# A change to a kernel

A Trainium2 kernel in raw Bass. Each change is traced through the code before it is run; then its result is given, and at the end why.

## The inputs

From the reference program:

~~~python
kernel_name = 'mk_lm_tower_d2_tok_ids512_r4_30dbb5'
~~~

The reference program's inputs, by name, type and shape:

~~~text
x: int32 [8, 500]
fside_BS_value: float32 [8, 500]
L0_tok_emb_table: float32 [15000, 128]
L0_tok_w_val: float32 [500, 128]
L0_tok_b_val: float32 [500, 128]
L0_tok_gamma_g: float32 [128]
L0_tok_beta_g: float32 [128]
L0_tok_gamma_v: float32 [128]
L0_tok_beta_v: float32 [128]
L0_attn_ln_gamma: float32 [128]
L0_attn_ln_beta: float32 [128]
L0_attn_Win: float32 [128, 128]
L0_attn_bin_: float32 [128]
L0_attn_Wout: float32 [128, 128]
L0_attn_bout: float32 [128]
L0_attn_Lambda_re: float32 [32, 64]
L0_attn_Lambda_im: float32 [32, 64]
L0_attn_Bmat: float32 [32, 64]
L0_attn_C_re: float32 [32, 64]
L0_attn_C_im: float32 [32, 64]
L0_attn_Dvec: float32 [32]
L0_ffn_Wr: float32 [128, 8]
L0_ffn_br: float32 [8]
L0_ffn_W1: float32 [8, 128, 512]
L0_ffn_b1: float32 [8, 512]
L0_ffn_W2: float32 [8, 512, 128]
L0_ffn_b2: float32 [8, 128]
L1_attn_Wq: float32 [128, 128]
L1_attn_bq: float32 [128]
L1_attn_Wk: float32 [128, 128]
L1_attn_bk: float32 [128]
L1_attn_Wv: float32 [128, 128]
L1_attn_bv: float32 [128]
L1_attn_Wo: float32 [128, 128]
L1_attn_bo: float32 [128]
L1_attn_samp_idx: int32 [2560]
L1_ffn_g1: float32 [128, 8]
L1_ffn_g2: float32 [8, 128, 8]
L1_ffn_W1: float32 [8, 8, 128, 256]
L1_ffn_b1: float32 [8, 8, 256]
L1_ffn_W2: float32 [8, 8, 256, 128]
L1_ffn_b2: float32 [8, 8, 128]
~~~

## The kernel

This version passes the check below. Parts that the changes do not touch are left out, as marked.

~~~python
from contextlib import ExitStack
import math
import concourse.bass as bass
from concourse import mybir
F32 = mybir.dt.float32
BF16 = mybir.dt.bfloat16
F16 = mybir.dt.float16
# ... lines 8 to 13 stand in the diff
D = 128
B, L = 8, 500
R = 125
J = L // R
NT = B * J
NC, NS, CS = 32, 64, 4
KA, KB = 16, 32
KROW = 1024
GM = L + (J - 1) * R
GROUPS = [(j, lo, hi) for j in range(J) for lo, hi in ((0, 3), (3, 6), (6, 8))]
# ... lines 24 to 27 left out
SPLIT = 5
class Ffn:
    def __init__(self, n, groups, experts, picks, hidden, wide, w1, b1, w2, b2):
        self.n, self.G, self.E, self.K = n, groups, groups * experts, picks
        self.HC = hidden // 128
        self.wide = wide
        self.names = w1, b1, w2, b2
        self.parts = [J * SPLIT, J * (B - SPLIT)] if n else [NT]
        self.part_blocks = [-(-t * R * picks // 128) for t in self.parts]
        self.blocks = sum(self.part_blocks)
        self.tiles = self.blocks + len(self.parts) * (self.E - 1)
        self.VE = len(self.parts) * self.E
        self.tab = self.tiles + 4 if n else self.tiles + 10
        self.turn_at = {self.turn_tile(n): n for n in range(2, self.blocks)}
        self.banks = self.E * NT // 512 or 1
        self.wcols = hidden + self.HC
        self.w1_at = 0 if n else W0_AT
        self.w2_at = self.w1_at + self.E * self.wcols
# ... lines 46 to 54 left out
U, RING = 4, 8
W0_AT = 24576
FFN = [Ffn(0, 1, 8, 2, 512, 8, "L0_ffn_W1", "L0_ffn_b1", "L0_ffn_W2", "L0_ffn_b2"),
       Ffn(1, 8, 8, 4, 256, 72, "L1_ffn_W1", "L1_ffn_b1", "L1_ffn_W2", "L1_ffn_b2")]
W2_EARLY = 16
A_AT = FFN[1].w2_at + W2_EARLY * 256
BIGC = FFN[1].w2_at + FFN[1].E * 256
TAB = FFN[1].tab
FIRST_TILES = FFN[1].part_blocks[0] + FFN[1].E - 1
# ... lines 64 to 68 left out
KEEP = {0: 32, 1: 67}
def ap(t, offset, dims):
    return bass.AP(tensor=t, offset=offset, ap=[list(d) for d in dims])
class Steps:
    def __init__(self, eng, sem):
        self.eng, self.sem, self.n = eng, sem, 0
    def did(self, instruction):
        self.n += 1
        instruction.then_inc(self.sem, 1)
        return self.n
    def then(self, instruction):
        self.did(instruction)
        self.settle()
    def settle(self):
        self.eng.wait_ge(self.sem, self.n)
def bank_plan():
# ... lines 85 to 95 left out
    for f in (0, 1):
# ... lines 97 to 99 left out
        plan += [(f"count{f}", 0, "dve")] + [(f"rank{f}", i, "dve") for i in range(FFN[f].banks)]
# ... lines 101 to 105 left out
        plan += [(f"holder{f}", i, "dve") for i in range(len(FFN[f].parts))] + pairs * f
# ... lines 107 to 114 left out
def tower_kernel(nc, a, out):
# ... lines 116 to 127 left out
    with ExitStack() as ctx:
# ... lines 129 to 133 left out
        def sb(name, shape, dt=F32):
            return ctx.enter_context(nc.sbuf_tensor(name, shape, dt))
        xrows = nc.dram_tensor("xrows", (R * NT, D), F32)
        results = [nc.dram_tensor(f"results{n}", (tiles * 128, D), F32)
                   for n, tiles in enumerate((FFN[0].tiles, FIRST_TILES, FFN[1].tiles - FIRST_TILES))]
# ... lines 139 to 142 left out
        big = sb("big", [128, BIGC])
        h = sb("h", [R, NT, D])
        wide = sb("wide", [128, 3 * NT * D])
# ... lines 146 to 151 left out
        cst = sb("cst", [128, 640])
        ident = cst[:, 0:128]
# ... lines 154 to 158 left out
        ids32 = early[0:NT, 0:R].bitcast(I32)
        ids32f = early[0:NT, 128:128 + R]
        val32 = early[0:NT, 256:256 + R]
        idsT = cst[:, 296:296 + NT].bitcast(I32)
        valT = cst[0:R, 264:264 + NT]
# ... lines 164 to 166 left out
        lnc = sb("lnc", [128, 4])
        rowv = aside[0:1, 9 * D:12 * D].rearrange("p (q d) -> p q d", q=3)
        ones = sb("ones", [128, 128])
        bnst = sb("bnst", [R, 2 * J, 6])
        mv = sb("mv", [R, NT, 2])
        rs = sb("rs", [R, NT])
        rs2 = sb("rs2", [R, NT])
        shift = sb("shift", [R, NT])
        bias3b = sb("bias3b", [3, 2 * D + 8], BF16)
        ssm5 = early[0:NC, 384:384 + 10 * NS].rearrange("c (q r n) -> c q r n", q=5, r=2)
        dskip = cst[0:KA, 232:232 + NC]
        sp5 = early[:, 1024:1024 + 5 * NC].rearrange("p (q c) -> p q c", q=5)
        cc = early[:, 1184:1184 + 2 * NC].rearrange("p (q c) -> p q c", q=2)
        alpha = sb("alpha", [128, 5])
        itI = cst[:, 136:136 + KA + KB].bitcast(I32)
        itF = cst[:, 184:184 + KA + KB]
# ... lines 183 to 195 left out
        ltri = sb("ltri", [128, 128], BF16)
        onesb = sb("onesb", [128, 128], BF16)
        tileno = sb("tileno", [128, TAB], F16)
        tileno_i = xbuf[:, 0:TAB].bitcast(I32)
        tokno = sb("tokno", [R, NT])
        holder = sb("holder", [128, HOLD], I32)
        ecolI = sb("ecolI", [128, 1], I32)
        ecol = sb("ecol", [128, 1])
        em8I = sb("em8I", [R, 8], I32)
        em8 = sb("em8", [R, 8])
# ... lines 206 to 216 stand in the diff
        begins0 = sb("begins", [R, 8])
        sofar0 = sb("sofar", [R, 8], BF16)
        ncol = sb("ncol", [128, 1])
        bbt = aside[0:R, 6 * D:7 * D]
        y = gw
        ys = xbuf[:, 0:8 * 512].rearrange("p (g t) -> p g t", g=8)
        wg = aside[:, 5 * D:6 * D]
        got = [zbuf[:, 2760 + D * n:2760 + D * n + D] for n in range(8)]
        def mask_views(f):
            c = FFN[f]
# ... lines 227 to 254 left out
        cT = cst[0:64, 128:128 + L]
        begins = [begins0[:, :], mask_views(1)["rest"][:, 0:128]]
        sofar = [sofar0[:, :], mask_views(1)["rest"][:, 128:192].bitcast(BF16)]
        over_at = W0_AT + 4 * FFN[1].E * NT // 2 + 256 + 512
        overs = [mask_views(0)["pick"][0:8, 0:FFN[0].tab // 2].bitcast(BF16), big[:, over_at:over_at + TAB // 2].bitcast(BF16)]
# ... lines 260 to 267 left out
        def slot_masks(f, g, part, engine):
            if f == 0:
                return {"dve": (0,), "pool": (1,), "act": (2, 3)}[engine]
# ... lines 271 to 273 left out
            return late[engine]
        def columns(c, part):
            if c.n == 0:
                return 0, HOLD
            first = sum(c.part_blocks[:part])
            return first, first + c.part_blocks[part]
        tail = big[:, A_AT:W0_AT]
        tail_at = 0
        def take(n, rows_=128):
# ... lines 283 to 285 left out
            assert tail_at <= W0_AT - A_AT
            return t
        uz = take(512)
        wqT, wkT, wvT, woT = (take(128) for _ in range(4))
# ... lines 290 to 303 left out
        batch_row, chosen = take(1, 64), take(1, 64).bitcast(I32)
# ... lines 305 to 322 left out
        PHASES = ((0, 6), (6, B))
# ... lines 324 to 332 left out
        class Ring:
            def __init__(self, c):
                o = 128 * KEEP[1] if c.n else NT * D
                def take(n, w):
                    nonlocal o
                    r = [wide[:, o + w * i:o + w * i + w] for i in range(n)]
                    o += n * w
                    assert o <= 3 * NT * D
                    return r
                self.blocks = wide[:, 0:128 * KEEP[c.n]]
                self.w1 = take(U, c.wcols)
                o = max(o, 2 * NT * D)
                self.rows, self.hid = take(RING, 128), take(2, 128 * c.HC)
                self.res = take(RING, 128)
                self.res2 = [wide[:, o - 256 * n:o - 256 * n + 256].rearrange("p (o d) -> p o d", o=2) for n in range(RING // 2, 0, -1)]
        block = ctx.enter_context(nc.Block())
# ... lines 349 to 355 left out
        def load_weights(eng, c):
            w1, b1, w2, _ = c.names
            g = "g e" if c.n else "e"
            src = a[w1].rearrange("g e d h -> (g e) d h") if c.n else a[w1]
            src2 = a[w2].rearrange("g e h d -> (g e) h d") if c.n else a[w2]
            w1v = big[:, c.w1_at:c.w1_at + c.E * c.wcols].rearrange("p (e w) -> p e w", e=c.E)
            w2v = big[:, c.w2_at:c.w2_at + c.E * c.HC * D].rearrange("p (e k d) -> p e k d", e=c.E, k=c.HC)
            hid = 128 * c.HC
            step = 8 if c.n else 4
            early = W2_EARLY if c.n else c.E
            for e in range(0, c.E, step):
                eng.dma_start(w1v[:, e:e + step, 0:hid], src[e:e + step].rearrange("e d h -> d e h")).then_inc(S(f"w{c.n}_ld"), 16)
                if e < early:
                    for i in range(e, e + step):
# ... lines 370 to 393 stand in the diff
        def earlier_rows(c, u):
            return 16 * len(range(u % RING, FFN[0].blocks, RING)) if c.n else 0
        def stored(c, tiles, u):
            return 16 * (len(range(u, tiles, RING)) + 1)
        def pick_of(n):
            b, i = n // 16, n % 16
            return i // J, J * b + i % J
        def store_rows(sp, c):
            sp.wait_ge(S(f"x{c.n + 1}_act"), B if c.n else B // 2)
# ... lines 403 to 406 left out
        def expert_dma(sp, c):
            p = f"f{c.n}_"
            if c.n:
                w2v = big[:, c.w2_at:c.w2_at + c.E * c.HC * D].rearrange("p (e k d) -> p e k d", e=c.E, k=c.HC)
                src2 = a[c.names[2]].rearrange("g e h d -> (g e) h d")
                sp.wait_ge(S("emptied_dve"), nth[at["outa", 1]])
                for i in range(W2_EARLY, c.E):
                    if i == (W0_AT - c.w2_at) // 256:
                        sp.wait_ge(S("f1_placed"), 1)
                    sp.dma_start(w2v[:, i], src2[i].rearrange("(k h) d -> h k d", k=c.HC)).then_inc(S("w1_late"), 16)
            ring = Ring(c)
# ... lines 418 to 421 left out
            def tiles(first_tile, count):
                for u in range(1, count, 2):
                    sp.wait_ge(S(p + "res_ready"), first_tile + (u + 3))
                    sp.dma_start(pair(first_tile // 2 + u // 2),
                                 ring.res2[u // 2]).then_inc(S(p + f"res_st{u - 1}"), 16)
            for i in range(c.tiles // RING):
                tiles(i * RING, RING)
            rest = c.tiles % RING
            tiles(c.tiles - rest, rest)
            for u in range(0, RING, 2):
                sp.wait_ge(S(p + f"res_st{u}"), 16 * (c.tiles // RING + (u < rest) + 1))
            sp.wait_ge(S(p + "w1_ready"), c.tiles + 5)
            sp.wait_ge(S(p + "hid_dve"), c.tiles + 3)
            sp.wait_ge(S(p + "hid_act"), c.tiles + 3)
            sp.sem_inc(S(p + "results_in"), 1)
        def expert_vector(dve, c, combine_pick):
            p, ring, v = f"f{c.n}_", Ring(c), nc.vector
            w1v = big[:, c.w1_at:c.w1_at + c.E * c.wcols]
            half = c.HC // 2
            hid = 128 * c.HC
            def stage(w1, u):
                v.tensor_copy(ring.w1[u % U], w1v[:, bass.ds(w1, c.wcols)]).then_inc(S(p + "w1_ready"), 1)
            def turn(n):
                kept = 128 * (n % KEEP[c.n])
                v.tensor_copy(ring.blocks[:, kept:kept + 128], ps[:, n % 2, 0:128]).then_inc(S(p + "blocks_in"), 1)
            def rectify(u):
                w = ring.w1[u % U]
                for k in range(half, c.HC):
                    last = v.tensor_scalar(ring.hid[u % 2][:, 128 * k:128 * k + 128], ps[:, 4 + u % 2, 128 * k:128 * k + 128],
                                           w[:, hid + k:hid + k + 1], 0.0, ALU.add, ALU.max)
                last.then_inc(S(p + "hid_dve"), 1)
# ... lines 453 to 471 stand in the diff
                        dve.wait_ge(S(p + "turned"), n + 1)
# ... lines 473 to 481 stand in the diff
            for i in range(0, c.tiles, RING):
                tiles(i, min(RING, c.tiles - i))
            words.free()
        def expert_scalar(act, c):
            p, ring, s = f"f{c.n}_", Ring(c), nc.scalar
            half, hid = c.HC // 2, 128 * c.HC
            def rectify(u):
                w = ring.w1[u % U]
                for k in range(half):
                    last = s.activation(ring.hid[u % 2][:, 128 * k:128 * k + 128], ps[:, 2 + u % 2, 128 * k:128 * k + 128],
# ... lines 492 to 495 left out
            for u in range(0, RING, 2):
# ... lines 497 to 500 left out
            def tiles(first_tile, count):
                for u in range(count):
                    act.wait_ge(S(p + "hid_filled"), first_tile + (u + 4))
                    rectify(u + 1)
                    act.wait_ge(S(p + "res_filled"), first_tile + (u + 3))
                    if u % 2 == 0:
                        act.wait_ge(S(p + f"res_st{u}"), first_tile * (16 // RING) + 16)
                    s.copy(ring.res[u], ps[:, 6 + u % 2, 0:D]).then_inc(S(p + "res_ready"), 1)
            for i in range(c.tiles // RING):
                tiles(i * RING, RING)
            tiles(c.tiles // RING * RING, c.tiles % RING)
        def expert_tensor(pe, c):
            p, ring, t = f"f{c.n}_", Ring(c), nc.tensor
            w2v = big[:, c.w2_at:c.w2_at + c.E * c.HC * D]
            def turn(u):
                t.transpose(ps[:, u % 2, 0:128], ring.rows[u % RING], ident).then_inc(S(p + "turned"), 1)
            def first(u, kept):
                turned = ring.blocks[:, bass.ds(kept, 128)]
                for k in range(c.HC):
                    last = t.matmul(ps[:, (2 if k < c.HC // 2 else 4) + u % 2, 128 * k:128 * k + 128], ring.w1[u % U][:, 128 * k:128 * k + 128],
                                    turned, start=True, stop=True)
                last.then_inc(S(p + "hid_filled"), 1)
            def second(w2, u):
                w = w2v[:, bass.ds(w2, c.HC * D)]
                for k in range(c.HC):
# ... lines 526 to 532 stand in the diff
            turn(0)
            pe.wait_ge(S("row_ld1"), 16 + earlier_rows(c, 1))
            turn(1)
            pe.wait_ge(S(p + "w1_ready"), 3)
            pe.wait_ge(S(p + "blocks_in"), 1)
            first(0, 0)
# ... lines 539 to 544 stand in the diff
                        pe.wait_ge(S(f"row_ld{n % RING}"), 16 * (n // RING) + 16 + earlier_rows(c, n))
                        pe.wait_ge(S(p + "blocks_in"), n - 1)
                        turn(n)
# ... lines 548 to 559 stand in the diff
        def attention_dma(sp):
            sp.wait_ge(S("emptied_dve"), nth[at["cntrow", 0]])
            every = stack[6 * DK:SROWS].rearrange("p w o h t -> p w (o h t)")
            sp.dma_start(every[:, 0, :].rearrange("p (n t) -> p n t", t=R),
                         onesb[0:1, 0:R].unsqueeze(1).broadcast_to([1, 2 * H * J, R])).then_inc(S("mask_in"), 16)
            sp.dma_start(every[:, 1, :].rearrange("p (n t) -> p n t", t=L),
                         maskrow.unsqueeze(1).broadcast_to([1, 2 * H, L])).then_inc(S("mask_in"), 16)
            def store_part(b, n, ready):
                sp.wait_ge(S(ready), b + 1)
                sp.dma_start(ap(parts_d, (b * 6 + n) * D * L, [[L, D], [3 * D * L, 2], [1, L]]),
# ... lines 570 to 589 left out
        @block.sync
        def _(sp):
            def load(dst, src, sem):
                sp.dma_start(dst, src).then_inc(S(sem), 16)
            load(ids32[:, :], a["x"].rearrange("b (j p) -> (b j) p", p=R), "ld_ids")
            load(val32[:, :], a["fside_BS_value"].rearrange("b (j p) -> (b j) p", p=R), "ld_ids")
            load(wv, a["L0_tok_w_val"].rearrange("(j p) d -> p j d", p=R), "ld_wv")
            load(bv, a["L0_tok_b_val"].rearrange("(j p) d -> p j d", p=R), "ld_wv")
            for q, n in enumerate(["Lambda_re", "Lambda_im", "C_re", "C_im", "Bmat"]):
                for r in range(2):
                    load(ssm5[:, q, r, :], a["L0_attn_" + n], "ld_ssm")
            sp.wait_ge(S("dskip_zero"), 1)
            load(dskip[KA - 1:KA, :], a["L0_attn_Dvec"].rearrange("(o n) -> o n", o=1), "ld_ssm")
            for q, n in enumerate(["gamma_g", "beta_g", "gamma_v", "beta_v"]):
                load(rows[:, q, :], a["L0_tok_" + n].partition_broadcast(R), "ld_val")
            load(wsm[:, 0, :], a["L0_attn_Win"], "ld_w")
            load(wsm[:, 1, :], a["L0_attn_Wout"], "ld_w")
            load(lnc[:, 0:1], a["L0_attn_ln_gamma"].rearrange("(d o) -> d o", o=1), "ld_w")
            load(lnc[:, 1:2], a["L0_attn_ln_beta"].rearrange("(d o) -> d o", o=1), "ld_w")
            load(rowv[:, 0, :], a["L0_attn_bin_"].rearrange("(o d) -> o d", o=1), "ld_w")
            load(bias3[:, 0:D], a["L0_attn_bout"].partition_broadcast(3), "ld_bias")
            load(bias3[:, D:2 * D], a["L1_attn_bo"].partition_broadcast(3), "ld_bias")
            load(bias3[:, 2 * D:], a["L0_ffn_br"].partition_broadcast(3), "ld_bias")
            load(wr[:, 0, 0:8], a["L0_ffn_Wr"], "ld_router")
            load(wr[:, 1, 0:8], a["L1_ffn_g1"], "ld_router")
            load(wr[:, 1, 8:72].rearrange("p (g e) -> p g e", g=8), a["L1_ffn_g2"].rearrange("g d e -> d g e"), "ld_router")
            load(b1r[0:32, 0, :], a["L0_ffn_b1"].rearrange("e (k h) -> (e k) h", k=4), "ld_router")
            load(b1r[:, 1, :], a["L1_ffn_b1"].rearrange("g e (k h) -> (g e k) h", k=2), "ld_router")
            load(b2[0:8, 0, :], a["L0_ffn_b2"], "ld_router")
            load(b2[:, 1, :], a["L1_ffn_b2"].rearrange("g e d -> (g e) d"), "ld_router")
# ... lines 620 to 629 left out
            load_weights(sp, FFN[0])
            for w, n in enumerate("qkvo"):
                load(wraw[:, w, :], a["L1_attn_W" + n].rearrange("(h d) i -> d h i", h=H) if w < 2 else a["L1_attn_W" + n], "ld_attn")
                load(arow[:, w, :], a["L1_attn_b" + n].rearrange("(o d) -> o d", o=1), "ld_attn")
            load(sidx.bitcast(I32), a["L1_attn_samp_idx"].rearrange("(p s) -> p s", p=128), "ld_attn")
            load_weights(sp, FFN[1])
            for f in (0, 1):
                store_rows(sp, FFN[f])
                expert_dma(sp, FFN[f])
                if f == 0:
                    attention_dma(sp)
            for b in range(B):
                sp.wait_ge(S("f1_combined"), FFN[1].K * J * (b + 1))
# ... lines 643 to 645 left out
        @block.gpsimd
        def _(pool):
# ... lines 648 to 658 left out
            for col, top, bot in ((0, math.pi / 2, 0.0), (1, 0.0, -math.pi / 2), (2, math.pi / 2, math.pi)):
                me.then(gp.memset(alpha[0:64, col:col + 1], top))
# ... lines 661 to 667 left out
            me.did(gp.iota(tokno[:, :].bitcast(I32), pattern=[[1, NT]], base=-MIDROW, channel_multiplier=NT))
            me.did(gp.iota(tileno_i, pattern=[[1, TAB]], base=0, channel_multiplier=0))
            me.did(gp.iota(ecolI[:, :], pattern=[[0, 1]], base=0, channel_multiplier=1))
            me.settle()
            me.then(gp.iota(ecolI[64:128, :], pattern=[[0, 1]], base=64 - 1 + FFN[1].part_blocks[0], channel_multiplier=1))
            gp.iota(em8I[:, :], pattern=[[1, 8]], base=-8, channel_multiplier=0).then_inc(S("iota2_ready"), 1)
            pool.wait_ge(S("ids_ready"), 1)
            for t in range(NT):
                gp.indirect_dma_start(tbuf[:, D * t:D * t + D], None, a["L0_tok_emb_table"],
                                      bass.IndirectOffsetOnAxis(ap=idsT[:, t:t + 1], axis=0)
# ... lines 678 to 691 left out
            me.did(gp.iota(i500.bitcast(I32), pattern=[[1, L]], base=0, channel_multiplier=0))
            me.did(gp.iota(batch_row.bitcast(I32), pattern=[[0, 1]], base=0, channel_multiplier=1))
            me.then(gp.memset(own16, 1.0))
            me.then(gp.affine_select(out=own16, in_=own16, compare_op=ALU.is_ge, fill=0.0, base=0,
                                     pattern=[[-DK, H]], channel_multiplier=1))
            gp.affine_select(out=own16, in_=own16, compare_op=ALU.is_ge, fill=0.0, base=DK - 1,
                             pattern=[[DK, H]], channel_multiplier=-1).then_inc(S("aconst_ready"), 1)
            for f in (0, 1):
                c = FFN[f]
                q = f"f{f}_"
# ... lines 702 to 718 left out
                ring = Ring(c)
                for j in range(c.blocks):
                    if j == c.part_blocks[0]:
                        wait_evac(pool, f"holder{f}", 1)
                    if j >= RING:
                        pool.wait_ge(S(q + "turned"), j - RING + 1)
                    gp.indirect_dma_start(ring.rows[j % RING], None, xrows[:, :],
                                          bass.IndirectOffsetOnAxis(ap=holder[:, j:j + 1], axis=0)
                                          ).then_inc(S(f"row_ld{j % RING}"), 16)
                def take_pick(n):
# ... lines 729 to 731 left out
                    gp.indirect_dma_start(ring.rows[n % 8], None, results[1 if n < FIRST_PICKS else 2][:, :],
                                          bass.IndirectOffsetOnAxis(ap=place[f][:, k, t:t + 1], axis=0)
                                          ).then_inc(S(f"got{n % 8}"), 16)
                if f:
                    pool.wait_ge(S(q + "turned"), c.blocks)
                    for u in range(0, RING, 2):
# ... lines 738 to 741 left out
                def first_rest(b):
                    pool.wait_ge(S("part1_ready"), b + 1)
                    gp.tensor_tensor(out=qk_rest, in0=qk_rest, in1=parts[:, :, 0, :], op=ALU.subtract).then_inc(S("rest_ready"), 1)
                def second_rest(b):
                    pool.wait_ge(S("part2_ready"), b + 1)
                    pool.wait_ge(S("rest_ready"), b + 1)
                    gp.tensor_tensor(out=parts[:, :, 2, :], in0=qk_rest, in1=parts[:, :, 1, :], op=ALU.subtract).then_inc(S("parts_ready"), 1)
                def gather(n):
# ... lines 750 to 755 left out
                    gp.indirect_dma_start(got[n % 8], None, results[f][:, :],
                                          bass.IndirectOffsetOnAxis(ap=place[f][:, k, t:t + 1], axis=0)
# ... lines 758 to 765 left out
                if f == 0:
# ... lines 767 to 787 left out
                    for ph in range(2):
                        n = phase(ph)[1]
                        pool.wait_ge(S("chosen_ready"), ph + 1)
                        gp.indirect_dma_start(picked[0:n, :], None, xattn[:, :], bass.IndirectOffsetOnAxis(ap=chosen[0:n, :], axis=0)
# ... lines 792 to 795 left out
        @block.vector
        def _(dve):
# ... lines 798 to 817 left out
            def logits(f, b):
                c, m = FFN[f], mask_views(f)
# ... lines 820 to 830 left out
            def route(c, me, dve):
                f, m = c.n, mask_views(c.n)
                TT, TS = v.tensor_tensor, v.tensor_scalar
                q = f"f{f}_"
# ... lines 835 to 843 left out
                def top(src, hot, n, best, index):
# ... lines 845 to 860 left out
                if f == 0:
                    me.did(v.tensor_copy(m["rest"][:, 0:256], m["lg"]))
                    top(lg, oh[0], 1, small(0, 1), small(2, 1))
                    without(lg, oh[0], flat)
                    top(lg, oh[1], 1, small(1, 1), small(2, 1))
                    r = m["rest"][:, 0:256].rearrange("p (i e t) -> p i e t", i=1, e=8)
                    me.did(TT(out=r, in0=r, in1=over_e(small(0, 1), 1), op=ALU.subtract))
                    TT(out=small(1, 1), in0=small(1, 1), in1=small(0, 1), op=ALU.subtract).then_inc(S("soft_in"), 1)
# ... lines 869 to 879 left out
                else:
                    le = m["le"].rearrange("p (g e t) -> p g e t", g=8, e=8)
                    tmp = m["tmp"].rearrange("p (g e t) -> p g e t", g=8, e=8)
                    top(lg, oh[0], 1, small(0, 1), small(12, 1))
                    without(lg, oh[0], flat)
                    top(lg, oh[1], 1, small(1, 1), small(13, 1))
# ... lines 886 to 891 left out
                    top(rest, eh[0], 2, small(4, 2), small(14, 2))
                    without(rest, eh[0], flat)
                    top(rest, eh[1], 2, small(6, 2), small(16, 2))
                    me.did(TT(out=small(10, 2), in0=small(6, 2), in1=small(4, 2), op=ALU.subtract))
                    TT(out=small(1, 1), in0=small(1, 1), in1=small(0, 1), op=ALU.subtract).then_inc(S("soft_in"), 1)
                    dve.wait_ge(S("soft_out"), 2)
                    me.did(TS(small(0, 1), small(1, 1), 1.0, None, ALU.add))
                    me.then(TS(small(4, 2), small(10, 2), 1.0, None, ALU.add))
# ... lines 900 to 937 left out
                TT(out=m["before"], in0=m["upto"], in1=m["members"], op=ALU.subtract).then_inc(S(q + "counted"), 1)
                wait_bank(dve, f"count{f}")
                pc = bank(at[f"count{f}", 0])
                last_block = ncol[0:c.VE, :]
                me.did(TS(last_block, pc[0:c.VE, 128:129], 127.0, 1.0 / 128.0, ALU.add, ALU.mult))
                if f:
                    me.did(v.tensor_copy(begin[:, 1:c.E], pc[0:R, 0:c.E - 1]))
                    emptied(TS(begin[:, c.E + 1:c.VE], pc[0:R, c.E:c.VE - 1], 128.0 * c.part_blocks[0], None, ALU.add))
                else:
                    emptied(v.scalar_tensor_tensor(begin[:, 1:c.E], tileno[0:R, 1:c.E], float(SPAN), pc[0:R, 0:c.E - 1], ALU.mult, ALU.add))
                me.settle()
                me.then(TS(last_block, last_block, 127.0 / 256.0, MAGIC, ALU.subtract, ALU.add))
                me.then(TS(last_block, last_block, MAGIC, 1.0, ALU.subtract, ALU.max))
                TS(overs[f], tileno[0:c.VE, 0:c.tab], ecol[0:c.VE, :], last_block, ALU.subtract, ALU.is_ge).then_inc(S(q + "counted"), 1)
                dve.wait_ge(S("emptied_dve"), nth[at[f"count{f}", 0]])
                ne = c.E // c.banks
                for i in range(c.banks):
# ... lines 955 to 958 left out
                    for n, part in enumerate(c.parts):
                        at_ = c.E * n + ne * i
                        last = TT(out=slots[:, w].rearrange("p (e t) -> p e t", t=NT)[:, :, lo:lo + part],
                                  in0=bank(at[f"rank{f}", i])[0:R, 0:ne * NT].rearrange("p (e t) -> p e t", t=NT)[:, :, lo:lo + part],
                                  in1=begin[:, at_:at_ + ne].unsqueeze(2).broadcast_to([R, ne, part]), op=ALU.add)
                        lo += part
                        if lo < NT:
                            me.did(last)
                    emptied(last)
                wait_bank(dve, f"expert{f}")
                tab = c.tab
                one, block, wrap, second = (m["tmp"][0:1, tab * n:tab * n + tab] if f else
# ... lines 971 to 993 stand in the diff
                        me.then(TT(out=m["tmp"], in0=flat(oh[k]), in1=S_, op=ALU.mult))
                        me.then(v.tensor_reduce(out=sm[:, k, :], in_=m["tmp"].rearrange("p (e t) -> p t e", t=NT), axis=AX.X, op=ALU.add))
                else:
                    s4 = S_.bitcast(I16)[:, 0:2048].rearrange("p (g e t) -> p g e t", g=8, e=8)
                    w16, rest16 = m["tmp"].bitcast(I16)[:, 0:2048], m["rest"].bitcast(I16)[:, 0:512]
                    for i in range(2):
                        hot_g = hotb[:, 256 * i:256 * i + 256].rearrange("p (g t) -> p g t", g=8).unsqueeze(2).broadcast_to([R, 8, 8, NT])
                        me.then(TT(out=w16.rearrange("p (g e t) -> p g e t", g=8, e=8), in0=s4, in1=hot_g, op=ALU.mult))
                        me.then(TT(out=w16[:, 0:1024], in0=w16[:, 0:1024], in1=w16[:, 1024:2048], op=ALU.add))
# ... lines 1003 to 1010 left out
                of, within = sm[:, 4:4 + c.K, :], sm[:, 8:8 + c.K, :]
                if f:
                    experts = of.rearrange("p (i j) t -> p j i t", i=2)
                    groups_first = sm[:, 8:10, :]
                    lo = J * SPLIT
                    me.did(TS(groups_first[:, :, 0:lo], sm[:, 12:14, 0:lo], 8.0, 72.0, ALU.mult, ALU.add))
                    me.then(TS(groups_first[:, :, lo:], sm[:, 12:14, lo:], 8.0, 72.0 + c.E - 1 - FIRST_TILES, ALU.mult, ALU.add))
                    for j in range(2):
                        me.did(TT(out=experts[:, j], in0=groups_first, in1=sm[:, 14 + 2 * j:16 + 2 * j, :], op=ALU.add))
                    me.settle()
                else:
                    me.then(TS(of, sm[:, 0:c.K, :], (SPAN - 1) / 2.0, 1.0 / SPAN, ALU.subtract, ALU.mult))
                    me.then(TS(of, of, MAGIC, None, ALU.add))
                    me.then(TS(of, of, MAGIC, None, ALU.subtract))
                    me.then(v.scalar_tensor_tensor(sm[:, 0:c.K, :], of, -float(SPAN), sm[:, 0:c.K, :], ALU.mult, ALU.add))
                me.then(v.scalar_tensor_tensor(place[f][0:R, 0:c.K, :], of, 128.0, sm[:, 0:c.K, :], ALU.mult, ALU.add))
                me.then(TS(of, sm[:, 0:c.K, :], 63.5, 1.0 / 128.0, ALU.subtract, ALU.mult))
                me.then(TS(of, of, MAGIC, None, ALU.add))
                me.then(TS(of, of, MAGIC, None, ALU.subtract))
                v.scalar_tensor_tensor(within, of, -128.0, sm[:, 0:c.K, :], ALU.mult, ALU.add).then_inc(S(q + "placed"), 1)
                hot_slot, hot_tile, _ = hot_views(f)
                dve.wait_ge(S(q + "placed"), 1)
                def take_holder(part):
                    lo, hi = columns(c, part)
                    wait_bank(dve, f"holder{f}", part)
                    emptied(TS(holder[:, lo:hi], bank(at[f"holder{f}", part])[:, 0:hi - lo], float(MIDROW), None, ALU.add))
                for g, (part, k, b) in enumerate(hot_groups(c)):
# ... lines 1038 to 1040 left out
                    for j in slot_masks(f, g, part, "dve"):
                        t = J * b + j
                        me.did(TS(hot_slot[:, g % 2, j], tileno[0:R, 0:128], sm[:, 8 + k, t:t + 1], None, ALU.is_equal))
                    me.settle()
                    for j in range(J):
                        t = J * b + j
                        last = TS(hot_tile[:, g % 2, j, 0:hi - lo], tileno[0:R, lo:hi], sm[:, 4 + k, t:t + 1], tokno[:, t:t + 1], ALU.is_equal, ALU.mult)
# ... lines 1048 to 1055 left out
            TT, TS = v.tensor_tensor, v.tensor_scalar
# ... lines 1057 to 1084 left out
            def attention_weights(me, dve):
                dve.wait_ge(S("ld_attn"), 16 * 9)
                dve.wait_ge(S("aconst_ready"), 1)
                me.did(v.tensor_copy(i500, i500.bitcast(I32)))
                me.did(v.tensor_copy(qk_bias.rearrange("p w (d h) -> p w d h", h=H), arow[:, 0:2, :].rearrange("p w (h d) -> p w d h", h=H)))
                me.did(v.tensor_reduce(out=own8, in_=ident.rearrange("p (d h) -> p h d", h=H), axis=AX.X, op=ALU.add))
                me.then(v.tensor_copy(batch_row, batch_row.bitcast(I32)))
                me.then(TS(batch_row, batch_row, (H - 1) / 2.0, 1.0 / H, ALU.subtract, ALU.mult))
                me.then(TS(batch_row, batch_row, MAGIC, None, ALU.add))
                me.did(TS(batch_row, batch_row, MAGIC, float(L), ALU.subtract, ALU.mult))
                me.then(v.tensor_copy(sidf, sidx.bitcast(I32)))
                me.then(TS(shi, sidf, 0.0, float(L), ALU.is_lt, ALU.mult))
                me.then(TT(out=sidf, in0=sidf, in1=shi, op=ALU.add))
                me.then(TS(sidf, sidf, 0.0, float(L - 1), ALU.max, ALU.min))
                me.then(TS(shi, sidf, float(R), None, ALU.is_ge))
                for k in range(2, J):
                    me.then(v.scalar_tensor_tensor(shi, sidf, float(R * k), shi, ALU.is_ge, ALU.add))
                me.then(v.scalar_tensor_tensor(slo, shi, -float(R), sidf, ALU.mult, ALU.add))
# ... lines 1103 to 1116 left out
                emptied(TS(maskrow, bank(at["cntrow", 0])[0:1, 0:L], 0.0, -1e30, ALU.is_equal, ALU.mult))
            def combine(b):
                for i in range(J * FFN[0].K):
                    n = J * FFN[0].K * b + i
# ... lines 1121 to 1126 left out
                dve.wait_ge(S("f0_combined"), FFN[0].K * J * (b + 1))
            taken = Ring(FFN[1]).rows
# ... lines 1129 to 1135 left out
            def attention(me, dve):
                for b in range(3):
                    combine(b)
                    variance(h, b, b + 1)
                    if b == 1:
                        dve.wait_ge(S("part1_ready"), 1)
                        TT(out=qk_rest, in0=qk_rest, in1=parts[:, :, 0, :], op=ALU.subtract).then_inc(S("rest_ready"), 1)
                        dve.wait_ge(S("part2_ready"), 1)
                        dve.wait_ge(S("rest_ready"), 1)
                        TT(out=parts[:, :, 2, :], in0=qk_rest, in1=parts[:, :, 1, :], op=ALU.subtract).then_inc(S("parts_ready"), 1)
# ... lines 1146 to 1193 left out
            def index(me, dve, ph):
# ... lines 1195 to 1197 left out
                TS(chosen[0:n, :], i8f[0:n, :], batch_row[0:n, :], float(L * PHASES[ph][0]), ALU.add, ALU.add).then_inc(S("chosen_ready"), 1)
# ... lines 1199 to 1206 left out
            def take_u(dve, ph):
                lo, n = phase(ph)
                first = uz.offset + (72 if ph == 0 else 64) * PHASES[ph][0]
                take_piece(dve, "u", ph, lambda p: v.tensor_copy(
                    bass.AP(tensor=uz.tensor, offset=first, ap=[list(uz.ap[0]), [72, n // H], [1, H]]),
                    p[:, 0:n].rearrange("p (b h) -> p b h", h=H)))
            def shift_scores(me, dve, ph):
# ... lines 1214 to 1221 left out
                TS(nmx[0:n, :], nmx[0:n, :], -SCALE, None, ALU.mult).then_inc(S("nmx_ready"), 1)
            def take_att(me, dve, ph):
# ... lines 1224 to 1229 left out
                TS(att[0:n, :], att[0:n, :], asum[0:n, :], None, ALU.mult).then_inc(S("att_ready"), 1)
# ... lines 1231 to 1236 left out
            def take_ctx(me, dve, ph):
# ... lines 1238 to 1247 left out
                TS(ctxb[:, b0:b0 + nb, :], ctxv[:, b0:b0 + nb].unsqueeze(2).broadcast_to([128, nb, R]), bcol[:, 2:3], None, ALU.add
# ... lines 1249 to 1282 left out
            def add_context(b):
# ... lines 1284 to 1286 left out
                row = bank(at["outa", i])[0:R, D * k:D * k + D].unsqueeze(1).broadcast_to([R, J, D])
                me.did(TT(out=hv, in0=row, in1=hv, op=ALU.add))
# ... lines 1289 to 1300 left out
            me.then(v.tensor_copy(tokno[:, :], tokno[:, :].bitcast(I32)))
# ... lines 1302 to 1310 left out
            for j in range(J):
                me.did(v.scalar_tensor_tensor(wvb[:, j, :], wv[:, j, :], wbm[:, 0, j, 0:1], bv[:, j, :], ALU.subtract, ALU.mult))
# ... lines 1313 to 1347 left out
            me.then(v.tensor_scalar(qn, qn, MAGIC, None, ALU.subtract))
# ... lines 1349 to 1358 left out
            for j in range(J):
                v.scalar_tensor_tensor(bvg[:, j, :], bv[:, j, :], wbm[:, 1, j, 0:1], rows[:, 2, :], ALU.subtract, ALU.mult
                                       ).then_inc(S("bvg_ready"), 1)
            for j in range(J):
                me.did(v.scalar_tensor_tensor(wvg[:, j, :], wv[:, j, :], wbm[:, 0, j, 0:1], rows[:, 2, :], ALU.subtract, ALU.mult))
            me.settle()
            dve.wait_ge(S("bvg_ready"), J)
            v.tensor_copy(cst[0:1, 128:129], valT[0:1, 0:1]).then_inc(S("values_read"), 1)
# ... lines 1367 to 1373 left out
            me.then(v.tensor_tensor(out=pa, in0=pa, in1=pa2, op=ALU.subtract))
# ... lines 1375 to 1381 left out
            v.tensor_copy(cst[:, 512:640], lnc[:, 1:2].broadcast_to([128, 128])).then_inc(S("wg_ready"), 1)
# ... lines 1383 to 1438 left out
            me.then(v.tensor_tensor(out=rest3, in0=bias3, in1=part3, op=ALU.subtract))
# ... lines 1440 to 1442 left out
            me.then(v.tensor_tensor(out=rest3, in0=rest3, in1=part3, op=ALU.subtract))
# ... lines 1444 to 1461 left out
            for f in (0, 1):
                c = FFN[f]
                q = f"f{f}_"
# ... lines 1465 to 1486 left out
                w1v = big[:, c.w1_at:c.w1_at + c.E * c.wcols].rearrange("p (e w) -> p e w", e=c.E)
                emptied(v.tensor_copy(w1v[:, :, 128 * c.HC:], bank(at[f"b1T{f}", 0])[:, 0:c.E * c.HC].rearrange("p (e k) -> p e k", e=c.E)))
# ... lines 1489 to 1496 left out
                else:
                    inside = len([n for n in range(c.tiles - COMBINE_AT) if n % COMBINE_STEP])
                    assert inside <= FIRST_PICKS
# ... lines 1500 to 1509 left out
        @block.scalar
        def _(act):
# ... lines 1512 to 1515 left out
            def gates_turned(f, b):
                wait_bank(act, f"cT{f}", b)
                emptied(s.copy(cT[0:FFN[f].E, :], bank(at[f"cT{f}", b])[0:FFN[f].E, 0:L]))
# ... lines 1519 to 1521 left out
            def normalize(n, b, src, dst, done):
                act.wait_ge(S("scales_ready"), n + 1)
                for t in range(J * b, J * b + J):
                    last = s.activation(dst[:, t, :], src[:, t, :], ACT.Identity, bias=shift[:, t:t + 1], scale=rs[:, t:t + 1])
# ... lines 1526 to 1539 left out
            for b in range(B):
                for t in range(J * b, J * b + J):
                    last = s.activation(vw[:, t, :], bvg[:, t % J, :], ACT.Identity, scale=val_root[:, t:t + 1])
# ... lines 1543 to 1565 left out
            for f in (0, 1):
                c = FFN[f]
# ... lines 1568 to 1587 left out
                hot_slot, _, far = hot_views(f)
                for g, (part, k, b) in enumerate(hot_groups(c)):
# ... lines 1590 to 1592 left out
                    for j in masks:
                        t = J * b + j
                        me.did(s.activation(far[:, g % 2, j - J // 2], tileno[0:R, 0:128], ACT.Abs, bias=sm[:, 8 + k, t:t + 1], scale=-1.0))
                    me.settle()
                    s.activation(hot_slot[:, g % 2, masks[0]:], far[:, g % 2, masks[0] - J // 2:], ACT.Relu, bias=ones[0:R, 0:1],
                                 scale=-1.0).then_inc(S(f"f{f}_hot_slot_act"), 1)
# ... lines 1599 to 1604 left out
                if f == 0:
# ... lines 1606 to 1608 left out
                    for b in range(B):
# ... lines 1610 to 1614 left out
                        s.activation(xbar[:, b:b + 1], p[:, 0:1], ACT.Identity, scale=1.0 / NSAMP).then_inc(S("front_read"), 1)
                        p = front_bank(b, 2)
                        me.then(s.activation(kcol[:, b:b + 1], p[:, 0:1], ACT.Identity, bias=bcol[:, 1:2]))
                        s.activation(kcol[:, b:b + 1], kcol[:, b:b + 1], ACT.Identity, bias=bcol[:, 1:2], scale=-1.0
                                     ).then_inc(S("front_read"), 1)
                        act.wait_ge(S("front_read"), 5 * b + 3)
                        if 2 <= b < B - 1:
                            for i in range(J * FFN[0].K):
                                n = J * FFN[0].K * (b + 1) + i
                                k, tile = i // J, J * (b + 1) + i % J
                                act.wait_ge(S(f"got{n % 8}"), 16 * (n // 8 + 1))
                                s.activation(got[n % 8][0:R, :], got[n % 8][0:R, :], ACT.Identity,
                                             scale=gate[0][:, k, tile:tile + 1]).then_inc(S("weighted"), 1)
# ... lines 1628 to 1640 left out
                    for stage in range(2):
                        n = phase(stage)[1]
                        act.wait_ge(S("nmx_ready"), stage + 1)
# ... lines 1644 to 1658 left out
        def _(pe):
# ... lines 1660 to 1906 left out
            for f in (0, 1):
# ... lines 1908 to 1950 left out
                hot_slot, hot_tile, _ = hot_views(f)
# ... lines 1952 to 1967 left out
                for g, (part, k, group_batch) in enumerate(hot_groups(c)):
# ... lines 1969 to 1971 left out
                    first = g == (c.K * SPLIT if part else 0)
# ... lines 1973 to 2000 left out
                pe.wait_ge(S(q + "res_ready"), c.tiles + 2)
                pe.wait_ge(S(q + "hid_dve"), c.tiles + 3)
                pe.wait_ge(S(q + "hid_act"), c.tiles + 3)
# ... lines 2004 to 2027 left out
~~~

## The check

Each version is built for the chip and then run in the instruction-level simulator with its race detector on. The run must end, and the outputs must be finite and agree with the reference within bounds. A version can fail by a data race, a semaphore race, a deadlock, NaN or inf, wrong values, a read of memory that it has not written, or a refusal by the build. The simulator fills memory that was never written with NaN and refuses most reads of bytes that still belong to an earlier tile.

## Change 1, to the kernel above

~~~diff
--- before.py
+++ after.py
@@ -8,6 +8,7 @@
 I32 = mybir.dt.int32
 I16 = mybir.dt.int16
 U32 = mybir.dt.uint32
+U8 = mybir.dt.uint8
 ALU = mybir.AluOpType
 ACT = mybir.ActivationFunctionType
 AX = mybir.AxisListType
@@ -206,11 +207,11 @@
         wr = sb("wr", [128, 2, 72])
         b2 = sb("b2", [64, 2, D])
         b1r = sb("b1r", [128, 2, 128])
-        table = sb("table", [1, 2 * TAB], I32)
+        table = sb("table", [1, 4 * TAB], U8)
         w0 = 2 * FFN[0].tab
-        assert 2 * w0 <= 2 * TAB <= 512
-        tile_tables = [table[0:1, 0:w0], cst[0:1, 128:128 + 2 * TAB].bitcast(I32)]
-        stage_tables = [table[0:1, w0:2 * w0], table[0:1, 0:2 * TAB]]
+        assert w0 % 16 == 0 and w0 + FFN[0].tab <= TAB
+        tile_tables = [table[0:1, 0:w0], table[0:1, TAB:3 * TAB]]
+        stage_tables = [table[0:1, w0:w0 + FFN[0].tab], table[0:1, 3 * TAB:4 * TAB]]
         place = [sb("place", [128, 4, NT], I32)] * 2
         gate = [sb("gate", [R, 4, NT])] * 2
         sm = sb("sm", [R, 18, NT])
@@ -370,24 +371,16 @@
                         eng.dma_start(w2v[:, i], src2[i].rearrange("(k h) d -> h k d", k=c.HC)).then_inc(S(f"w{c.n}_ld"), 16)
         def weight_loads(c):
             return c.E // (8 if c.n else 4) + (W2_EARLY if c.n else 8)
-        def pairs_of(engine, table, tau, n, top_a, top_b):
-            _, words = nc.values_load_multi_w_load_instructions(
-                table[0:1, bass.ds(tau * 2, 2 * n)], engines=[engine], min_val=0, max_val=max(top_a, top_b),
-                skip_runtime_bounds_check_because="the tables hold clipped numbers of experts and places in the ring")
-            def within(word, top):
-                return nc.s_assert_within(word, 0, top, skip_runtime_bounds_check_because="the tables hold clipped numbers")
-            return [within(w, top_a) for w in words[0::2]], [within(w, top_b) for w in words[1::2]]
         class Words:
-            def __init__(self, engine, p, table, first, top_a, top_b):
-                self.engine, self.table, self.first, self.tops = engine, table, first, (top_a, top_b)
-                self.regs = [engine.alloc_register(f"{p}word{n}") for n in range(2 * RING)]
-                for u in range(0, RING, 2):
-                    self.load(0, u)
-            def load(self, first_tile, u):
-                self.engine.reg_load(self.regs[2 * u:2 * u + 4], self.table[0:1, bass.ds((first_tile + (self.first + u)) * 2, 4)])
-            def value(self, u, which):
-                word = self.engine.snap(self.regs[2 * u + which], min_val=0, max_val=max(self.tops))
-                return nc.s_assert_within(word, 0, self.tops[which], skip_runtime_bounds_check_because="the tables hold clipped numbers")
+            def __init__(self, engine, p, count, tops):
+                self.engine, self.tops = engine, tops
+                self.regs = [engine.alloc_register(f"{p}word{n}") for n in range(count)]
+            def load(self, row, at_):
+                self.engine.reg_load(self.regs, row[0:1, at_:at_ + len(self.regs)])
+            def value(self, n, which, scale):
+                word = self.engine.snap(self.regs[n], min_val=0, max_val=max(self.tops))
+                word = nc.s_assert_within(word, 0, self.tops[which], skip_runtime_bounds_check_because="the tables hold clipped numbers")
+                return word * scale
             def free(self):
                 for r in self.regs:
                     self.engine.free_register(r)
@@ -453,19 +446,20 @@
             dve.sem_inc(S(p + "w1_ready"), 2)
             dve.sem_inc(S(p + "hid_dve"), 2)
             dve.wait_ge(S(f"w{c.n}_ld"), 16 * weight_loads(c))
-            w1, _ = pairs_of(mybir.EngineType.DVE, stage_tables[c.n], 0, 2, (c.E - 1) * c.wcols, (KEEP[c.n] - 1) * 128)
-            words = Words(dve, p, stage_tables[c.n], 2, (c.E - 1) * c.wcols, (KEEP[c.n] - 1) * 128)
+            words = Words(dve, p, RING, (c.E - 1, KEEP[c.n] - 1))
+            words.load(tile_tables[c.n], 0)
             dve.wait_ge(S("bank_filled"), nfill[at[f"holder{c.n}", len(c.parts) - 1]])
             stage(0, 0)
             dve.wait_ge(S(p + "turned"), 1)
             v.tensor_copy(ring.blocks[:, 0:128], ps[:, 0, 0:128]).then_inc(S(p + "blocks_in"), 1)
-            stage(w1[0], 1)
+            stage(words.value(2, 0, c.wcols), 1)
             dve.wait_ge(S(p + "turned"), 2)
             v.tensor_copy(ring.blocks[:, 128:256], ps[:, 1, 0:128]).then_inc(S(p + "blocks_in"), 1)
-            stage(w1[1], 2)
+            stage(words.value(4, 0, c.wcols), 2)
             dve.wait_ge(S(p + "hid_filled"), 3)
             rectify(0)
             def tiles(first_tile, count):
+                words.load(stage_tables[c.n], first_tile)
                 for u in range(count):
                     if first_tile + u in c.turn_at:
                         n = c.turn_at[first_tile + u]
@@ -473,9 +467,7 @@
                         turn(n)
                     dve.wait_ge(S(p + "hid_filled"), first_tile + (u + 4))
                     rectify(u + 1)
-                    stage(words.value(u, 0), u + 3)
-                    if u % 2 and first_tile + u + RING < c.tiles:
-                        words.load(first_tile + RING, u - 1)
+                    stage(words.value(u, 0, c.wcols), u + 3)
                     n = first_tile + u - COMBINE_AT
                     if c.n and n >= 0 and n % COMBINE_STEP:
                         combine_pick(n - n // COMBINE_STEP - 1)
@@ -526,7 +518,7 @@
                     last = t.matmul(ps[:, 6 + u % 2, 0:D], ring.hid[u % 2][:, 128 * k:128 * k + 128],
                                     w[:, D * k:D * k + D], start=k == 0, stop=k == c.HC - 1)
                 last.then_inc(S(p + "res_filled"), 1)
-            words = Words(pe, p, tile_tables[c.n], 0, (c.E - 1) * c.HC * D, (KEEP[c.n] - 1) * 128)
+            words = Words(pe, p, 2 * RING, (c.E - 1, KEEP[c.n] - 1))
             pe.sem_inc(S(p + "hid_filled"), 2)
             pe.sem_inc(S(p + "res_filled"), 2)
             pe.wait_ge(S("row_ld0"), 16 + earlier_rows(c, 0))
@@ -539,6 +531,7 @@
             if c.n:
                 pe.wait_ge(S("w1_late"), 16 * (c.E - W2_EARLY))
             def tiles(first_tile, count):
+                words.load(tile_tables[c.n], 2 * first_tile)
                 for u in range(count):
                     if first_tile + u in c.turn_at:
                         n = c.turn_at[first_tile + u]
@@ -548,12 +541,10 @@
                     if first_tile + u + 1 < c.tiles:
                         pe.wait_ge(S(p + "blocks_in"), c.blocks_for(first_tile + u + 1))
                     pe.wait_ge(S(p + "w1_ready"), first_tile + (u + 4))
-                    first(u + 1, words.value(u, 1))
+                    first(u + 1, words.value(2 * u + 1, 1, 128))
                     pe.wait_ge(S(p + "hid_dve"), first_tile + (u + 3))
                     pe.wait_ge(S(p + "hid_act"), first_tile + (u + 3))
-                    second(words.value(u, 0), u)
-                    if u % 2 and first_tile + u + RING < c.tiles:
-                        words.load(first_tile + RING, u - 1)
+                    second(words.value(2 * u, 0, c.HC * D), u)
             for i in range(0, c.tiles, RING):
                 tiles(i, min(RING, c.tiles - i))
             words.free()
@@ -971,23 +962,19 @@
                                             (m["tmp"][0:1, 0:tab] if n == 0 else m["rest"][0:1, tab * n - tab:tab * n]) for n in range(4))
                 emptied(TS(one, bank(at[f"expert{f}", 0])[0:1, 0:tab], float(c.VE - 1), None, ALU.min))
                 dve.wait_ge(S("emptied_dve"), nth[at[f"expert{f}", 0]])
-                keep = KEEP[f]
+                keep = float(KEEP[f])
                 numbers = tileno[0:1, 0:tab]
-                tiles_, stages_ = (t_.rearrange("o (t w) -> o t w", w=2) for t_ in (tile_tables[f], stage_tables[f]))
+                tiles_ = tile_tables[f].rearrange("o (t w) -> o t w", w=2)
+                me.did(TT(out=block, in0=numbers, in1=one, op=ALU.subtract))
                 if f:
-                    me.did(TT(out=block, in0=numbers, in1=one, op=ALU.subtract))
                     me.then(TS(second, one, float(c.E), None, ALU.is_ge))
                     me.did(TT(out=block, in0=block, in1=second, op=ALU.add))
                     me.then(v.scalar_tensor_tensor(one, second, -float(c.E), one, ALU.mult, ALU.add))
-                else:
-                    me.did(TT(out=block, in0=numbers, in1=one, op=ALU.subtract))
-                me.did(TS(tiles_[:, :, 0], one, float(c.HC * D), None, ALU.mult))
-                me.did(TS(stages_[:, 0:tab - 1, 0], one[:, 1:tab], float(c.wcols), None, ALU.mult))
-                me.then(TS(wrap, numbers, float(keep), -128.0 * keep, ALU.is_ge, ALU.mult))
-                me.did(v.scalar_tensor_tensor(stages_[:, :, 1], numbers, 128.0, wrap, ALU.mult, ALU.add))
+                me.did(v.tensor_copy(tiles_[:, :, 0], one))
+                me.did(v.tensor_copy(stage_tables[f][:, 0:tab - 3], one[:, 3:tab]))
                 me.settle()
-                me.then(TS(wrap, block, float(keep), -128.0 * keep, ALU.is_ge, ALU.mult))
-                me.then(v.scalar_tensor_tensor(tiles_[:, 0:tab - 1, 1], block[:, 1:tab], 128.0, wrap[:, 1:tab], ALU.mult, ALU.add))
+                me.then(TS(wrap, block, keep, -keep, ALU.is_ge, ALU.mult))
+                me.then(TT(out=tiles_[:, 0:tab - 1, 1], in0=block[:, 1:tab], in1=wrap[:, 1:tab], op=ALU.add))
                 S_ = m["slot"]
                 if f == 0:
                     for k in range(2):
~~~

### Trace

1. Hunks in order.
- Adds `U8`.
- `table` becomes `[1, 4 * TAB]` uint8. `tile_tables` and `stage_tables` are all views of it, and `cst[0:1, 128:...]` is no longer a table. New assert.
- `pairs_of` removed. `Words` holds `count` registers, loads them with one `reg_load`, and `value` multiplies by `scale`.
- Vector prologue: 8 registers loaded from `tile_tables[c.n]` at 0, words 2 and 4 used.
- Vector `tiles`: loads `stage_tables` at `first_tile`; the mid-loop reload is removed.
- Tensor: 16 registers, no load in the constructor; `tiles` loads `tile_tables` at `2 * first_tile`; mid-loop reload removed.
- `route`: tables now hold unscaled expert and block numbers as bytes; the stage table is shifted by 3.
- No semaphore, PSUM bank or wait line is added or removed.

2. Sizes. FFN0: `parts = [32]`, blocks = ceil(32·125·2/128) = ceil(62.5) = 63, tiles = 63 + 7 = 70, tab = 80, `w0` = 160. FFN1: parts 20 and 12 give ceil(10000/128) = 79 and ceil(6000/128) = 47, blocks 126, tiles = 126 + 2·63 = 252, tab = `TAB` = 256. The assert reads 160 % 16 == 0 and 240 <= 256, and holds. Byte ranges in `table`: tile0 0..159, stage0 160..239, tile1 256..767, stage1 768..1023. All four are disjoint, so FFN1's writes cannot meet FFN0's loads. `table` shrinks from 2048 to 1024 bytes.

3. What `route` writes. `tiles_[:, :, 0]` gets `one[t]` for all t: even bytes. `tiles_[:, 0:tab - 1, 1]` gets `block[t+1] + wrap[t+1]`: odd bytes except the last (159 of tile0, 511 of tile1). `stage_tables[f][:, 0:tab - 3]` gets `one[t+3]`: entries 0..76 for FFN0 and 0..252 for FFN1. Entries 77..79 and 253..255 stay unwritten.

4. Do the values fit a byte? `one` is clipped to `VE - 1` (7, or 127 and then reduced by 64 where it is at least 64), so it is at most 63. For FFN1, `block` = t − one + second. For real tiles it lies in 0..125 and wraps at 67 into 0..66. At t = 255 with clipped 127 it is 129, wrapped to 62. For FFN0, block[t] at t = 70 is 63, wrapped once at 32 to 31. From t = 71 it is 32..40, above the top of 31, but still a byte, and step 7 checks whether it is used. All are small whole numbers, exact in the fp32 path.

5. Ordering on VectorE in `route`. The `block` subtraction is `me.did`, and for f = 1 the following `me.then` settles it, as before. The two `tensor_copy` read `one` after `dve.wait_ge(S("emptied_dve"), ...)` (f = 0) or after the settled `scalar_tensor_tensor` (f = 1). `me.settle()` precedes `wrap`, and `me.then` precedes the final `TT`, which is itself settled. The removed `me.then(TS(wrap, numbers, ...))` only fed the removed stage column. The vector engine's own `reg_load`s come after these settles in its program.

6. Vector indices. Prologue: bytes 0..7 of the tile table, all written; word 2 = one[1], word 4 = one[2]. The old `w1[0]`, `w1[1]` were `stages_[0,0]` = one[1]·wcols and `stages_[1,0]` = one[2]·wcols, so they agree. Loop: the old `first` = 2 gave `stages_[ft+2+u, 0]` = one[ft+u+3]·wcols; the new entry ft+u is one[ft+u+3], times `c.wcols`. These match for ft = 0 (one[3..10]) and ft = 32 (one[35..42]).

7. Tensor indices. Word 2u is one[ft+u], scaled by `c.HC * D`; word 2u+1 is the wrapped block[ft+u+1], scaled by 128. Both equal the old products. FFN0's last group is ft = 64, count 6: bytes 128..143, all written (below 159). The highest block used is t = 70, value 31, within top 31. The values 32 and 33 in registers 13 and 15 are loaded but never snapped. FFN1's last group is ft = 248, count 4: bytes 496..511. PE's wait for the table lies in lines left out; the old constructor loaded earlier in the same function, and the new load comes later, so that order is kept.

8. Is a load wider than what was written? `load` always reads `len(self.regs)` entries, whatever `count` is.
- Vector, FFN0, ft = 64: entries 64..71, all below 77, written.
- Vector, FFN1, ft = 240: entries 240..247, written.
- Vector, FFN1, ft = 248: `row[0:1, 248:256]` reads entries 248..255, and 253, 254, 255 are outside `0:tab - 3` = 0:253. These are `table` bytes 1021..1023.
- Tensor, FFN1, ft = 248: `row[0:1, 496:512]` includes byte 511, the slot `tiles_[255, 1]`, outside `0:tab - 1`. This is `table` byte 767.

9. Does anything else write those bytes? FFN0's views end at byte 239. No printed line writes `table` outside `route`, and the diff adds no memset. Did the passing code read such gaps too? Its reload was guarded by `first_tile + u + RING < c.tiles`: at ft = 240 it passed for u = 1 and 3 only. Tensor then loaded pairs 248..251, and vector, with `first` = 2, pairs 250..253, all below the unwritten pair 255. So the old code never touched an unwritten entry, and the new code reads four such bytes on every schedule.

10. Are the unwritten values used? With count 4, vector snaps registers 0..3 (entries 248..251) and tensor snaps 0..7 (bytes 496..503). The stale bytes land in registers 5..7 and 15, which are freed unread. No wrong value or NaN follows; the fault is the read itself, which the check lists as a failure. Whether the simulator tests every byte of a `reg_load`, the Trainium skill does not say.

11. Register reuse. The reload now sits at the head of each group, after the previous group's last `stage` or `second` in program order. The old code likewise reloaded registers right behind their users on the same engine. Here each offset is `word * scale`, a lowered expression computed after a fresh `snap`, so the value is taken from the register after each load.

12. Legality. A uint8 operand may start at any byte by the Trainium skill's "SBUF — State Buffer" page, so the strided byte writes are aligned. Load offsets are multiples of 8 (vector) and 16 (tensor). Whether `reg_load` takes a uint8 source, or 16 registers at once where it took 4, the Trainium skill does not say; no printed line shows a refusal. `Words` holds 8 registers on VectorE (down from 16) and 16 on TensorE, plus temporaries for the products.

13. Weighing. Indices, scales and orderings all match the passing version, and no wait was lost. A build refusal over the byte-wide `reg_load` would come first but rests on unknown builder behaviour. The one fault certain on every schedule is the full-width load in FFN1's last group: vector reads stage entries 253..255 and tensor reads tile byte 511, none ever written. The forecast is a failure by a read of unwritten memory near the end of the second expert loop, with a pass as the alternative if register loads go unchecked.

Verdict before the run: it reads memory that it has not written, or goes out of bounds (chance of passing: 30 in 100).

### Result

The version read memory that it had not written, or went out of bounds.

~~~text
RuntimeError: Attempt to read data for sbuf tensor table (id: 31) accessed memory that's partially uninitialized
~~~

## Trying a fix

Step 8 found this: the message names `table`, "partially uninitialized", and the full-width `words.load` at `first_tile` 248 takes bytes 1021 to 1023 and 767. The cut message gives no offsets. A repair must write both tables' ends; doing so in `route` covers FFN0's gaps too.

~~~diff
--- before.py
+++ after.py
@@ -973,4 +973,6 @@
                 me.did(v.tensor_copy(tiles_[:, :, 0], one))
                 me.did(v.tensor_copy(stage_tables[f][:, 0:tab - 3], one[:, 3:tab]))
+                me.did(v.tensor_copy(stage_tables[f][:, tab - 3:tab], one[:, 0:3]))
+                me.did(v.tensor_copy(tiles_[:, tab - 1:tab, 1], one[:, 0:1]))
                 me.settle()
                 me.then(TS(wrap, block, keep, -keep, ALU.is_ge, ALU.mult))
~~~

Every byte of both views of each table is now written before the `me.settle()` that follows, so the last group's full-width loads find only written bytes. The padding lands in registers that are freed unread, and holds expert numbers that fit a byte. The two copies touch bytes no other line writes. They raise the count of `me` by two, which matters only if a left-out line fixes that count. Wrong values behind the first fault are possible but unlikely. Chance of passing: 87 in 100.

The patched version passed the check.

The run confirms that the unwritten bytes were the only obstacle to passing the check; it was not run on a chip. The wide loads now read written bytes. By the code the values in those bytes are never used, so the patch alters no result and only quiets the check. It adds two small copies per `route` call and keeps the whole change. "Every byte of both views of each table is now written before the `me.settle()` that follows" is false: the odd bytes of `tiles_` other than the last are written after that `me.settle()`, by the final `me.then(TT(out=tiles_[:, 0:tab - 1, 1], ...))`, which settles itself. "A repair must write both tables' ends" is false: by the code, loading only the entries that `count` needs would also do. FFN0's padding was not tested alone.

## Why change 1 failed

The rule comes from the check and the message: a `reg_load` that includes unwritten bytes fails even where the values are never used.

The passing kernel also left its last entries unwritten; its guard `first_tile + u + RING < c.tiles` kept the reloads short of them.

By the code, the loads stay inside `table` and the stray bytes land in registers not snapped again before `free`, so only the checker objects (chip not run).

The trace in hindsight. Step 8 decided it, comparing the fixed load width with the written ranges; step 9 found the old guard. One detail is false: step 1 says no wait line is removed, and step 13 that no wait was lost, but the dropped `me.then(TS(wrap, numbers, ...))` carried a wait through `settle`. The patched version drops it too and passed, so it did not matter.

The result settles step 10's doubt: the simulator rejects a load that includes unwritten bytes. It settles step 12's too: the build accepted a uint8 `reg_load` into 16 registers. The patched version keeps both, and also the reload placement of step 11 and the index and scale mapping of steps 6 and 7.

Step 7's order between the table writes and TensorE's load rested on left-out lines, as it said. Step 11's account of how `word * scale` is lowered was assumed. The 30 was generous, given a read certain on every schedule.

To carry over. When a guarded reload is replaced by a fixed-width load at the head of each group, compare the last, short group's range with the entries actually written, especially in tables filled by shifted slices such as `0:tab - 3`.
